# A change to a kernel

A Trainium2 kernel in raw Bass. Each change is traced through the code before it is run; then its result is given, and at the end why.

## The inputs

The reference program's inputs, by name, type and shape:

~~~text
L0_attn_x: float32 [8, 512, 128]
L0_ffn_weight: float32 [128, 128]
L1_attn_w_qkv: float32 [3072, 128]
L1_attn_w_out: float32 [128, 1024]
L1_attn_b_out: float32 [128]
L1_attn_ln_g: float32 [64]
L1_attn_ln_b: float32 [64]
L1_attn_w1: float32 [16, 64]
L1_attn_b1: float32 [16]
L1_attn_w2: float32 [1, 16]
L1_attn_b2: float32 [1]
L1_ffn_attn_norm_w: float32 [128]
L1_ffn_ffn_norm_w: float32 [128]
L1_ffn_wq: float32 [128, 128]
L1_ffn_wk: float32 [32, 128]
L1_ffn_wv: float32 [32, 128]
L1_ffn_wo: float32 [128, 128]
L1_ffn_gate_w: float32 [8, 128]
L1_ffn_expert_w: float32 [8, 128, 128]
~~~

## The kernel

This version passes the check below. Parts that the changes do not touch are left out, as marked.

~~~python
import concourse.bass as bass
from concourse import mybir
from contextlib import ExitStack
FP32 = mybir.dt.float32
BF16 = mybir.dt.bfloat16
ALU = mybir.AluOpType
ACT = mybir.ActivationFunctionType
AX = mybir.AxisListType
B, S, D = 8, 512, 128
R = 4
SEG = 64
TILES = B * R
CT = 8
CHUNKS = TILES // CT
DH, HEADS = 64, 16
PROJ = 16
TOP_K = 32
LOWEST = -3e38
HD4, KV4, NE = 8, 4, 8
KVD = KV4 * HD4
VW = 32
QT = S // 128
SLOTS = 6
# ... lines 24 to 35 left out
    def sb(self, name, shape, dt=FP32):
        return self.ctx.enter_context(self.nc.sbuf_tensor(self.tag + name, shape, dt))
# ... lines 38 to 45 left out
    def sems(self, names):
        return {n: self.sem(n) for n in names.split()}
def dilated_and_ternary_phase(nc, top, dram):
    with ExitStack() as ctx:
        ph = Phase(nc, ctx, "a_")
        sm = ph.sems(
            "loaded_first loaded zeroed ones eps ident_bf "
            "tern_abs tern_scale tern_steps tern_low tern_full part1 rest1 part2 parts parts_psum parts_out "
            "mean_w mean_w_out centred_psum centred "
            "s1_stats s1_mv s1_std s1_rstd s1_norm s1_n s1_nT_psum s1_nT s1_scores s1_E s1_sum s1_sq s1_O s1_ostats s1_omv "
            "s1_var s1_ostd s1_orstd s1_x s1_shift "
# ... lines 57 to 64 left out
        X = [top.X[:, tiles[c], :] for c in chunks]
# ... lines 66 to 76 left out
        small = lambda name, *shape: [ph.sb(f"{name}{c}", [128, CT, *shape]) for c in chunks]
        st = {s: small(f"st_{s}", 6) for s in ("s1_", "s1_o", "s2_", "s2_o", "s3_", "s3_q")}
        mv = {s: small(f"mv_{s}", 2) for s in st}
# ... lines 80 to 88 left out
        rest = ph.sb("rest", [128, D])
        part = ph.sb("part", [128, 3, D], BF16)
# ... lines 91 to 116 left out
                def moments(src, c, s):
                    for t in range(CT):
                        last = nc.vector.bn_stats(st[s][c][:, t, :], src(t))
                    last.then_inc(sm[s + "stats"], 1)
                    dve.wait_ge(sm[s + "stats"], done[c])
                    for t in range(CT):
                        last = nc.vector.bn_aggr(mv[s][c][:, t, :], st[s][c][:, t, :])
                    last.then_inc(sm[s + "mv"], 1)
# ... lines 125 to 310 left out
                def by_channel(s, c):
                    act.wait_ge(sm[s + "T_psum"], done[c])
                    nc.scalar.activation(nT[c][:, :, :], PS[c][:, :, :], ACT.Copy).then_inc(sm[s + "T"], 1)
# ... lines 314 to 402 left out
                def mm(out, lhsT, rhs, start=True, stop=True):
                    return nc.tensor.matmul(out, lhsT, rhs, start=start, stop=stop)
# ... lines 405 to 421 left out
                def attended(c):
                    pe.wait_ge(sm["s1_E"], done[c])
                    for t in range(CT):
                        last = mm(PS[c][:, t, :], expS[c][:, t, :], n[c][:, t, :])
                    last.then_inc(sm["s1_O"], 1)
# ... lines 427 to 481 left out
def gated_attention_phase(nc, top, dram):
# ... lines 483 to 493 stand in the diff
        index8 = ph.sb("index8", [B, TOP_K], mybir.dt.uint32)
        index_f = ph.sb("index_f", [B, TOP_K])
# ... lines 496 to 498 left out
        wide_index = ph.sb("wide_index", [B, B, TOP_K])
        wide_gate = ph.sb("wide_gate", [B, B, TOP_K])
        one = ph.sb("one", [128, 2])
        tables = ph.sb("tables", [128, S + NQ])
# ... lines 503 to 512 left out
        QK = ph.sb("QK", [128, HEADS // 2, 2, B * TOP_K])
# ... lines 514 to 519 stand in the diff
        dY = ph.sb("dY", [B, D])
        yu = ph.sb("yu", [B, D])
        diag = [ph.sb(f"diag{Q}", [128, HEADS, TOP_K]) for Q in range(NQ)]
        dmax = [ph.sb(f"dmax{Q}", [128, HEADS]) for Q in range(NQ)]
# ... lines 524 to 530 stand in the diff
        place = lambda h: h % 2 * (HEADS // 2) + h // 2
# ... lines 532 to 534 left out
        with nc.Block() as block:
            @block.sync
            def _(sp):
                sp.dma_start(tables[:, :], dram["tables"]).then_inc(sm["tables"], 16)
                for Q in range(NQ):
                    sp.dma_start(weights[Q][:, D:2 * D + 4], dram["ident_less"]).then_inc(sm["tables2"], 16)
            @block.gpsimd
            def _(pool):
                nc.gpsimd.memset(one[:, :], 1.0).then_inc(sm["one"], 1)
                later = top.N3[:, TILES // 2:, :].rearrange("p (b r) d -> p b r d", r=R)
                nc.gpsimd.tensor_tensor(pairs[:, :, :, :], later[:, :, 0:2, :], later[:, :, 2:4, :], ALU.add)\
                    .then_inc(sm["pairs"], 1)
# ... lines 547 to 560 stand in the diff
                pool.wait_ge(sm["zeroed"], NQ)
                for Q in range(NQ):
                    pool.wait_ge(sm["turned"], Q + 1)
                    nc.gpsimd.tensor_copy(PT[Q][96:128, :, 96:128], turned[Q][96:128, :, :]).then_inc(sm["blocks_p"], 1)
            @block.vector
            def _(dve):
                dve.wait_ge(sm["scores_psum"], 1)
                nc.vector.tensor_copy(SC[0][:, :], P1[0:B, 0, :]).then_inc(sm["scores_row"], 1)
                dve.wait_ge(sm["scores_row"], 1)
                for t in range(TOP_K // 8):
                    src, best = SC[t % 3], slice(8 * t, 8 * t + 8)
# ... lines 572 to 580 left out
                nc.vector.tensor_copy(index_f[:, :], index8[:, :]).then_inc(sm["index_f"], 1)
# ... lines 582 to 586 left out
                nc.vector.tensor_tensor(row_at[:, :], P0[:, 2, 0:NQ], tables[:, S:S + NQ], ALU.add).then_inc(sm["rows"], 1)
                nc.vector.tensor_copy(token[:, :], P0[:, 2, 0:NQ]).then_inc(sm["place_out"], 1)
# ... lines 589 to 642 left out
                for Q in range(NQ):
# ... lines 644 to 656 left out
                    dve.wait_ge(sm["zeroed"], NQ)
                    dve.wait_ge(sm["turned"], Q + 1)
                    nc.vector.tensor_copy(PT[Q][0:32, :, 0:32], turned[Q][0:32, :, :]).then_inc(sm["blocks_d"], 1)
                for Q in range(NQ):
# ... lines 661 to 670 stand in the diff
                nc.scalar.activation(egate[:, :], top8[:, :], ACT.Exp, scale=-1.0).then_inc(sm["exp_gate"], 1)
                act.wait_ge(sm["qk_psum"], 2)
                nc.scalar.activation(QK[:, HALF:, :, :], P0[:, :, :].rearrange("p i (k t) -> p i k t", k=2), ACT.Copy)\
                    .then_inc(sm["qk_out_a"], 1)
                act.wait_ge(sm["v_psum"], 1)
# ... lines 676 to 695 left out
                act.wait_ge(sm["zeroed"], NQ)
                for Q in range(NQ):
                    act.wait_ge(sm["turned"], Q + 1)
                    for j in range(1, 3):
# ... lines 700 to 709 stand in the diff
                    return nc.tensor.matmul(out, lhsT, rhs, start=start, stop=stop)
                def keep_busy(bank, times):
                    for _ in range(times):
                        mm(bank[0:64, 0:3 * D], top.ident_bf[:, 0:64], top.ternT[:, :, :])
# ... lines 714 to 777 left out
                for k in range(2):
                    for i in range(HEADS // 2):
                        last = mm(P0[0:B, 3, 256 + D * k:256 + D * k + D], mv_[:, i, B * k:B * k + B], top.w_outT[:, i, :],
                                  i == 0, i == HEADS // 2 - 1)
# ... lines 782 to 788 stand in the diff
                    pe.wait_ge(sm["blocks_p"], Q + 1)
                    for h in range(HEADS):
                        rows = slice(DH * (h % 2), DH * (h % 2) + DH)
                        last = mm((P0, P1)[Q][rows, h // 8, 128 * (h // 2 % 4):128 * (h // 2 % 4) + 128],
                                  V[:, Q, DH * h:DH * h + DH], PT[Q][:, place(h), :])
                    last.then_inc(sm["O_psum"], 1)
# ... lines 795 to 808 stand in the diff
FILLS = [(k + j, f) for k in range(0, HEADS, 2) for f in range(3) for j in range(2)]
SPANS = (((3, 0),), ((2, 0),), ((1, 0), (0, 256)))
def scores(nc, top, dst, c, k, f):
    rows = slice(64 * (k % 2), 64 * (k % 2) + SLOTS * HD4)
# ... lines 813 to 815 left out
        last = nc.tensor.matmul(dst[:, at:at + w], top.Qs[c][rows, h % 8, 128 * q:128 * q + 128],
                                top.Ks[c][rows, h // 4 % 2, 0:w], start=True, stop=True)
# ... lines 818 to 821 left out
        last = nc.vector.tensor_tensor_reduce(
            out=junk[:, at:at + w], in0=src[:, at:at + w], in1=top.wide_mask[:, 512 - w:512], scale=1.0,
            scalar=LOWEST, op0=ALU.add, op1=ALU.max, accum_out=top.mx[c][:, q, ORDER[k]:ORDER[k] + 1])
    return last
def load_stack(sp, top, dram, b, u):
    c = b % 2
    sp.wait_ge(top.stored[b], 96)
    for a in range(2):
# ... lines 830 to 832 left out
        sp.dma_start(top.Ks[c][at, u:u + 1, :], dram["k_load"](b, 2 * a + u, 1))\
            .then_inc(top.stacks[c][u], 16)
# ... lines 835 to 842 stand in the diff
        aT = [ph.sb(f"aT{c}", [128, S]) for c in two]
        Qp, Kp = top.Qp, top.Kp
# ... lines 845 to 852 stand in the diff
        PT = [ph.ps(f"PT{c}", [128, S]) for c in two]
        PQ = [ph.ps(f"PQ{c}", [128, S]) for c in two]
        PK = [ph.ps(f"PK{c}", [128, S]) for c in two]
        X, N4 = top.X, top.N4
        TURNS = range(-1, B + 3)
        S_ring = [PY[k][:, :, :].rearrange("p r d -> p (r d)") for k in two]
        LAST = B - 1
# ... lines 860 to 862 left out
        with nc.Block() as block:
            @block.sync
            def _(sp):
                for n in batches:
                    c = n % 3
                    for slot, times, qpart, kpart in PAIRS:
                        sp.wait_ge(sm["q3"], n + 1)
                        sp.wait_ge(sm["k3"], n + 1)
                        sp.dma_start(dram["q_store"](n, slot, times), Qp[c][:, qpart:qpart + times, :])\
                            .then_inc(top.stored[n], 16)
                        sp.dma_start(dram["k_store"](n, slot, times),
# ... lines 874 to 891 stand in the diff
                    pool.wait_ge(sm["q2"], n + 1)
# ... lines 893 to 935 stand in the diff
                    dve.wait_ge(sm["rstd"], n + 1)
                    dve.wait_ge(sm["x_mv"], n + 1)
                    nc.vector.scalar_tensor_tensor(out=nb[n][:, :], in0=x_mv[n][:, :, 0], scalar=-1.0,
                                                   in1=rs[n][:, 1, :], op0=ALU.mult, op1=ALU.mult)\
                        .then_inc(sm["norm"], 1)
# ... lines 941 to 947 left out
                def values(n):
                    dve.wait_ge(sm["v_psum"], n + 1)
                    nc.vector.tensor_copy(top.V4[:, R * n:R * n + R, :, 0:HD4],
                                          PT[n % 2][:, 0:R * KVD].rearrange("p (t g d) -> p t g d", t=R, g=KV4))\
                        .then_inc(sm["v_ready"], 1)
                def maxima_ahead(first, end):
                    for i in range(first, end):
                        k, f = FILLS[i]
# ... lines 956 to 976 stand in the diff
                    if turn - 1 in batches:
                        rests(turn - 1)
                    if turn - 1 == LAST:
# ... lines 980 to 982 left out
            def _(act):
                def normalise(n):
                    act.wait_ge(sm["norm"], n + 1)
                    wait(act, sm["aT_psum"], n - 1)
                    for t in range(R):
# ... lines 988 to 997 stand in the diff
                    nc.scalar.activation(std[n][:, 1, :], x_mv[n][:, :, 1], ACT.Sqrt, scale=1.0 + RMS_EPS,
                                         bias=rms_bias[:, :]).then_inc(sm["std"], 1)
                def by_channel(n):
                    act.wait_ge(sm["aT_psum"], n + 1)
                    wait(act, sm["v_psum"], n - 1)
                    nc.scalar.activation(aT[n % 2][:, :], PT[n % 2][:, :], ACT.Copy).then_inc(sm["aT"], 1)
                def first_parts(n):
                    if n >= 3:
                        act.wait_ge(top.stored[n - 3], 96)
                    for part, ps, s0, s1 in ((Kp, PK[n % 2][0:KVD, :], "k_psum", "k1"),
# ... lines 1008 to 1025 stand in the diff
                        deviations_x(turn)
                    if turn - 1 in batches:
                        first_parts(turn - 1)
            @block.tensor
            def _(pe):
                def mm(out, lhsT, rhs, start=True, stop=True):
                    return nc.tensor.matmul(out, lhsT, rhs, start=start, stop=stop)
                def keep_busy(n, times):
# ... lines 1034 to 1039 stand in the diff
                        mm(PY[n % 2][:, r, :], top.selT[n // 4][rows, 128 * r:128 * r + 128],
                           top.Y[n // 4][rows, :], True, False)
                        last = mm(PY[n % 2][:, r, :], top.first_row[rows, :], top.yU[n // 4][rows, :], False, True)
                    last.then_inc(sm["y_psum"], 1)
                def by_channel(n):
                    pe.wait_ge(sm["a"], n + 1)
                    wait(pe, sm["v_ready"], n - 1)
                    at = PT[n % 2][:, :].rearrange("c (p r) -> c r p", r=R)
                    for r in range(R):
                        last = nc.tensor.transpose(at[:, r, :], a[n % 2][:, r, :], top.ident[:, :])
                    last.then_inc(sm["aT_psum"], 1)
# ... lines 1051 to 1060 left out
                def scores_ahead(first, end):
                    for i in range(first, end):
# ... lines 1063 to 1065 left out
                        if i < 2:
                            pe.wait_ge(sm["x"], LAST + i)
# ... lines 1068 to 1070 left out
                for turn in TURNS:
# ... lines 1072 to 1080 stand in the diff
                scores_ahead(2, 5)
                project(LAST)
# ... lines 1083 to 1087 left out
    sm, best, logit, index, pick = top.moe, top.best[c], top.logit[c], top.index[c], top.pick[c]
# ... lines 1089 to 1093 left out
        last = nc.vector.max(best[:, t, :], logit[:, t, :])
# ... lines 1095 to 1098 left out
        last = nc.vector.max_index(index[:, t, :], best[:, t, :], logit[:, t, :])
# ... lines 1100 to 1104 left out
        last = nc.vector.tensor_tensor(
            pick[:, j, :, :], wide(top.indexf[c][:, :, j], NE),
            top.iota[:, 0:NE].rearrange("p (o e) -> p o e", o=1).broadcast_to([128, CT, NE]), ALU.is_equal)
    last.then_inc(sm["pick1"], 1)
def weigh(nc, dve, top, c):
    sm, w, pick = top.moe, top.w[c], top.pick[c]
# ... lines 1111 to 1130 left out
        last = nc.tensor.transpose(PA[:, t, :], src[:, t, :], top.ident[:, :])
# ... lines 1132 to 1136 left out
        last = nc.tensor.matmul(PA[:, t, :], lhsT, top.wo4T[:, :], start=True, stop=True)
# ... lines 1138 to 1141 left out
        last = nc.tensor.matmul(logits[:, NE * t:NE * t + NE], top.oT[c][:, t // 4, 128 * (t % 4):128 * (t % 4) + 128],
                                top.gate_expT[:, 0:NE], start=True, stop=True)
# ... lines 1144 to 1148 left out
        last = nc.tensor.matmul(dst[:, a, :], tokens, top.gate_expT[:, NE + 512 * a:NE + 512 * a + 512], start=True, stop=True)
# ... lines 1150 to 1152 left out
        ph = Phase(nc, ctx, "d_")
        sm = ph.sems("part1 rest1 part2 rest2 parts mT_psum mT ST P masked PV O_sb O_T O_raw rden O_tok half_power")
        two = range(2)
# ... lines 1156 to 1160 left out
        Qs, Ks, stacks = top.Qs, top.Ks, top.stacks
        mx, S_made, S_max = top.mx, top.scores["S"], top.scores["S_max"]
        rest = [ph.sb(f"rest{c}", [128, 2, QT, HEADS]) for c in two]
# ... lines 1164 to 1166 left out
        OT = [ph.sb(f"OT{k}", [128, S]) for k in two]
# ... lines 1168 to 1395 left out
                def mm(out, lhsT, rhs, start=True, stop=True):
                    return nc.tensor.matmul(out, lhsT, rhs, start=start, stop=stop)
# ... lines 1398 to 1484 left out
def experts_phase(nc, top, dram, out):
    with ExitStack() as ctx:
        ph = Phase(nc, ctx, "e_")
        sm = ph.sems("sq exp_psum scaled_d scaled_a halved summed total stats mv var dev rstd shift norm y y_own out stored")
        early = top.moe
        chunks = range(CHUNKS)
        two = range(2)
        small = lambda name, *shape, dt=FP32: [ph.sb(f"{name}{c}", [128, *shape], dt) for c in chunks]
        oT = top.oT
        hT = oT
        moe = small("moe", CT, D)
        rs, std = (small(name, CT) for name in ("rs", "std"))
        comb = top.comb
        st, mv = small("st", CT, 6), small("mv", CT, 2)
        PART = NE // 2
        T = [ph.sb(f"T{k}", [128, PART, D]) for k in range(4)]
        RING = 3
        PE_ = [t[:, :, :].rearrange("p a (e d) -> p (a e) d", d=D) for t in (*top.pT, ph.ps("PE", [128, 2, 512]))]
        PA = ph.ps("PA", [128, CT, D])
# ... lines 1504 to 1509 stand in the diff
        O4 = [top.O4[:, CT * c:CT * c + CT, :] for c in chunks]
        HEAD_AT = {2: 2, 3: 12}
        PE_STEPS = {0: "attention_by_channel", 3: "project", 6: "h_by_channel", 9: "gate"}
# ... lines 1513 to 1519 stand in the diff
        def group_due(u, step):
            g, off = divmod(u - GROUP_TURNS[step], HALF)
            return [g] if off == 0 and 0 <= g < GROUPS else []
        with nc.Block() as block:
            @block.sync
            def _(sp):
                for g in range(GROUPS):
                    sp.wait_ge(sm["out"], g + 1)
                    sp.dma_start(out[:, HALF * g:HALF * g + HALF, :], by_group(moe, g)).then_inc(sm["stored"], 16)
# ... lines 1529 to 1538 stand in the diff
                        .then_inc(early["ms"], 1)
# ... lines 1540 to 1542 left out
                def deviation(g):
                    pool.wait_ge(sm["mv"], g + 1)
                    nc.gpsimd.tensor_scalar(by_group(std, g), by_group(mv, g)[:, :, 1], 1.0, LN_EPS, ALU.mult, ALU.add)\
                        .then_inc(sm["var"], 1)
                    pool.wait_ge(sm["var"], g + 1)
                    nc.gpsimd.tensor_tensor(by_group(rs, g), by_group(std, g), top.half_power[:, 0:HALF], ALU.pow)\
                        .then_inc(sm["rstd"], 1)
                for u in TURNS:
# ... lines 1551 to 1559 left out
                    for step, c in due(u, POOL_STEPS):
# ... lines 1561 to 1571 stand in the diff
                    dve.wait_ge(early["proj"], c + 1)
# ... lines 1573 to 1582 left out
                def total(g):
                    dve.wait_ge(sm["summed"], HALF * g + HALF)
                    nc.vector.tensor_tensor(by_group(h, g), by_group(h, g), by_group(moe, g), ALU.add)\
                        .then_inc(sm["total"], 1)
                    dve.wait_ge(sm["total"], g + 1)
                    for t in range(HALF):
                        last = nc.vector.bn_stats(by_group(st, g)[:, t, :], by_group(h, g)[:, t, :])
                    last.then_inc(sm["stats"], 1)
                    dve.wait_ge(sm["stats"], g + 1)
                    for t in range(HALF):
# ... lines 1593 to 1600 stand in the diff
                                                   in1=by_group(rs, g), op0=ALU.mult, op1=ALU.mult)\
                        .then_inc(sm["shift"], 1)
# ... lines 1603 to 1608 stand in the diff
                    dve.wait_ge(sm["norm"], g + 1)
# ... lines 1610 to 1616 left out
                for u in TURNS:
                    if 0 <= u < TILES:
                        scale_tile(u)
                    for step, c in due(u, DVE_STEPS):
                        if step == "residual":
                            residual(c)
                        if step == "choose":
# ... lines 1624 to 1636 stand in the diff
                    act.wait_ge(early["oT_psum"], c + 1)
                    nc.scalar.activation(oT[c][:, :, :], by_batch(PA[:, :, :]), ACT.Copy).then_inc(early["oT"], 1)
                def h_by_channel(c):
                    act.wait_ge(early["hT_psum"], c + 1)
                    nc.scalar.activation(hT[c][:, :, :], by_batch(PA[:, :, :]), ACT.Copy).then_inc(early["hT"], 1)
                def mean_square(c):
                    act.wait_ge(early["h"], c + 1)
                    for t in range(CT):
# ... lines 1645 to 1653 stand in the diff
                    act.wait_ge(sm["norm"], g + 1)
                    for t in range(2 if g == LAST else HALF):
                        last = nc.scalar.activation(y[:, t, :], y[:, t, :], ACT.Identity,
                                                    bias=shift[:, t:t + 1], scale=rstd[:, t:t + 1])
                    last.then_inc(sm["y"], 1)
                for u in TURNS:
# ... lines 1660 to 1669 left out
                    for step, c in due(u, ACT_STEPS):
# ... lines 1671 to 1676 left out
                        if step == "exp_difference":
# ... lines 1678 to 1688 stand in the diff
                    return nc.tensor.matmul(out_, lhsT, rhs, start=start, stop=stop)
# ... lines 1690 to 1712 left out
def sandwich(nc, dram, out):
    with ExitStack() as ctx:
        top = Phase(nc, ctx)
        top.X = top.sb("X", [128, TILES, D])
        top.N3 = top.sb("N3", [128, TILES, D])
        top.N4 = top.N3
        top.V4 = top.sb("V4", [128, TILES, KV4, VW])
        top.shift = top.sb("shift", [128, TILES])
        top.O4 = top.sb("O4", [128, TILES, D])
        top.Qs = [top.sb(f"Qs{c}", [128, HEADS // 2, S], BF16) for c in range(2)]
        top.Ks = [top.sb(f"Ks{c}", [128, KV4 // 2, S], BF16) for c in range(2)]
        top.Qp = [top.sb(f"Qp{c}", [128, 3, S], BF16) for c in range(3)]
        top.Kp = [top.sb(f"Kp{c}", [KVD, 3, S], BF16) for c in range(3)]
        top.half_power = top.sb("half_power", [128, CT])
        top.scores = top.sems("mask_wide S S_max")
        top.rows_stored = top.sem("rows_stored")
        top.stored = [top.sem(f"stored{n}") for n in range(B)]
        top.moe = top.sems("oT_psum oT proj h squared sq ms rrms hT_psum hT logits scale best diff index picks pick1 ediff wden "
                           "w1 w2 comb0 comb0b comb")
        small = lambda name, *shape, dt=FP32: [top.sb(f"{name}{c}", [128, CT, *shape], dt) for c in range(CHUNKS)]
        top.sq, top.ms, top.rr = (small(name) for name in ("sq", "ms", "rr"))
        top.best, top.logit, top.index = small("best", 8), small("logit", NE), small("index", 8, dt=mybir.dt.uint32)
        top.indexf, top.comb = small("indexf", 2), small("comb", NE)
        top.pick = [top.sb(f"pick{c}", [128, 2, CT, NE]) for c in range(CHUNKS)]
        top.w = [top.sb(f"weights{c}", [128, 4, CT]) for c in range(CHUNKS)]
        top.stacks = [[top.sem(f"stacks{c}{u}") for u in range(2)] for c in range(2)]
# ... lines 1739 to 1764 left out
        top.wide_mask, top.masked_S = spare[:, 0, :], [spare[:, 1 + k, :] for k in range(3)]
# ... lines 1766 to 1771 stand in the diff
        top.gate_expT = top.sb("gate_expT", [128, NE + NE * D])
# ... lines 1773 to 1841 left out
~~~

## The check

Each version is built for the chip and then run in the instruction-level simulator with its race detector on. The run must end, and the outputs must be finite and agree with the reference within bounds. A version can fail by a data race, a semaphore race, a deadlock, NaN or inf, wrong values, a read of memory that it has not written, or a refusal by the build. The simulator fills memory that was never written with NaN and refuses most reads of bytes that still belong to an earlier tile.

## Change 1, to the kernel above

~~~diff
--- before.py
+++ after.py
@@ -483,11 +483,11 @@
     with ExitStack() as ctx:
         ph = Phase(nc, ctx, "b_")
         sm = ph.sems(
-            "scores_psum scores_row top8 index8 replaced zeroed one pairs quads tables tables2 index_f wide_index place_psum rows place_out "
+            "scores_psum scores_row top8 index8 replaced zeroed v4_zeroed one pairs quads tables tables2 index_f wide_index place_psum rows place_out "
             "exp_gate gate_den gate wide_gate gate_psum gate_col weights selT total_psum others gather_psum gq bars gathered "
             "qk_psum qk_out qk_out_a v_psum v_out v_out_a c_psum c_out yuc_psum yu_copy yu dy "
             "dots_psum diag_d diag_a dmax dmax0 centred probs em dsum den rden probs_n turned blocks_d blocks_a blocks_p "
-            "O_psum O_out O_out_a Y_psum Y")
+            "O_psum O_out O_out_a Y_psum yU_psum yU y_full y_stats y_mv y_std y_rstd y_norm")
         NQ = TILES // 16
         SC = [ph.sb(f"SC{j}", [B, S]) for j in range(3)]
         top8 = ph.sb("top8", [B, TOP_K])
@@ -514,6 +514,8 @@
         V = ph.sb("V", [128, NQ, HEADS * DH])
         mv_ = ph.sb("meanv", [128, HEADS // 2, 2 * B])
         yy = ph.sb("yy", [B, 2, D])
+        y_st, y_mv = ph.sb("y_st", [128, 2, 6]), ph.sb("y_mv", [128, 2, 2])
+        y_std, y_rs = ph.sb("y_std", [128, 2]), ph.sb("y_rs", [128, 2])
         pairs = ph.sb("pairs", [128, B // 2, 2, D])
         quads = ph.sb("quads", [128, B // 2, D])
         turned = [ph.sb(f"turned{Q}", [128, HEADS, TOP_K]) for Q in range(NQ)]
@@ -524,7 +526,7 @@
         em = [ph.sb(f"em{Q}", [128, HEADS]) for Q in range(NQ)]
         dsum = [ph.sb(f"dsum{Q}", [128, HEADS]) for Q in range(NQ)]
         PT = [top.O4[:, HEADS * Q:HEADS * Q + HEADS, :] for Q in range(NQ)]
-        OT = [ph.sb(f"OT{Q}", [128, HEADS // 2, 128]) for Q in range(NQ)]
+        OT = [pairs[:, :, :, :].rearrange("p b k d -> p (b k) d"), ph.sb("OT1", [128, HEADS // 2, 128])]
         P0 = ph.ps("P0", [128, 4, 512])
         P1 = ph.ps("P1", [128, 4, 512])
         HALF = HEADS // 4
@@ -547,14 +549,20 @@
                 pool.wait_ge(sm["pairs"], 1)
                 nc.gpsimd.tensor_tensor(quads[:, :, :], pairs[:, :, 0, :], pairs[:, :, 1, :], ALU.add)\
                     .then_inc(sm["quads"], 1)
+                for Q in range(NQ):
+                    nc.gpsimd.memset(PT[Q][:, :, :], 0.0).then_inc(sm["zeroed"], 1)
                 pool.wait_ge(top.rows_stored, 16 * CHUNKS)
                 pool.wait_ge(sm["rows"], 1)
                 for Q in range(NQ):
                     nc.gpsimd.indirect_dma_start(G[Q][:, :], None, dram["rows"],
                                                  bass.IndirectOffsetOnAxis(ap=row_at[:, Q:Q + 1], axis=0))\
                         .then_inc(rows_in[Q], 16)
-                for Q in range(NQ):
-                    nc.gpsimd.memset(PT[Q][:, :, :], 0.0).then_inc(sm["zeroed"], 1)
+                for c in range(2):
+                    nc.gpsimd.memset(top.Ks[c][:, :, :], -1.0)
+                nc.gpsimd.memset(top.V4[:, :, :, HD4:VW], 0.0).then_inc(sm["v4_zeroed"], 1)
+                pool.wait_ge(sm["v4_zeroed"], 1)
+                nc.gpsimd.memset(top.V4[:, :, :, HD4:HD4 + 1], 1.0).then_inc(sm["v4_zeroed"], 1)
+                pool.wait_ge(sm["v4_zeroed"], 2)
                 pool.wait_ge(sm["yu_copy"], 1)
                 nc.gpsimd.tensor_tensor(yu[:, :], yy[:, 0, :], top.b_out[:, :], ALU.add).then_inc(sm["yu"], 1)
                 nc.gpsimd.tensor_tensor(dY[:, :], yy[:, 1, :], yy[:, 0, :], ALU.subtract).then_inc(sm["dy"], 1)
@@ -661,10 +669,33 @@
                     dve.wait_ge(sm["O_psum"], Q + 1)
                     nc.vector.tensor_copy(OT[Q][:, 0:HALF, :], (P0, P1)[Q][:, 0, :].rearrange("p (i t) -> p i t", t=128))\
                         .then_inc(sm["O_out"], 1)
+                    if Q == 0:
+                        dve.wait_ge(sm["yU_psum"], 1)
+                        for j in range(NQ):
+                            last = nc.vector.tensor_copy(top.yU[j][:, :], (P0, P1)[j][:, 2, D:2 * D])
+                        last.then_inc(sm["yU"], 1)
+                        dve.wait_ge(sm["yU"], 1)
+                        nc.vector.bn_stats(y_st[:, 1, :], top.yU[0][:, :]).then_inc(sm["y_stats"], 1)
                 for Q in range(NQ):
                     dve.wait_ge(sm["Y_psum"], Q + 1)
-                    nc.vector.tensor_copy(top.Y[Q][:, :], (P0, P1)[Q][:, 2, 0:D])
-                    nc.vector.tensor_copy(top.yU[Q][:, :], (P0, P1)[Q][:, 2, D:2 * D]).then_inc(sm["Y"], 1)
+                    nc.vector.tensor_tensor(top.Y_full[Q][:, :], (P0, P1)[Q][:, 2, 0:D], top.yU[Q][:, :], ALU.add)\
+                        .then_inc(sm["y_full"], 1)
+                    if Q == 0:
+                        dve.wait_ge(sm["y_full"], 1)
+                        nc.vector.bn_stats(y_st[:, 0, :], top.Y_full[0][:, :]).then_inc(sm["y_stats"], 1)
+                        dve.wait_ge(sm["y_stats"], 2)
+                        for j in range(2):
+                            last = nc.vector.bn_aggr(y_mv[:, j, :], y_st[:, j, :])
+                        last.then_inc(sm["y_mv"], 1)
+                        dve.wait_ge(sm["y_std"], 1)
+                        nc.vector.reciprocal(y_rs[:, :], y_std[:, :]).then_inc(sm["y_rstd"], 1)
+                        dve.wait_ge(sm["y_rstd"], 1)
+                        for j, row in enumerate((top.Y_full[0], top.yU[0])):
+                            last = nc.vector.tensor_scalar(row[:, :], row[:, :], y_mv[:, j, 0:1], y_rs[:, j:j + 1],
+                                                           ALU.subtract, ALU.mult)
+                        last.then_inc(sm["y_norm"], 1)
+                        dve.wait_ge(sm["y_norm"], 1)
+                        nc.vector.tensor_tensor(top.Y[0][:, :], top.Y_full[0][:, :], top.yU[0][:, :], ALU.subtract)
             @block.scalar
             def _(act):
                 act.wait_ge(sm["top8"], TOP_K // 8)
@@ -700,10 +731,13 @@
                         rows = slice(32 * j, 32 * j + 32)
                         last = nc.scalar.activation(PT[Q][rows, :, rows], turned[Q][rows, :, :], ACT.Copy)
                     last.then_inc(sm["blocks_a"], 1)
+                nc.scalar.activation(y_rs[:, 0:1], top.eps[:, :], ACT.Sqrt)
                 for Q in range(NQ):
                     act.wait_ge(sm["O_psum"], Q + 1)
                     nc.scalar.activation(OT[Q][:, HALF:, :], (P0, P1)[Q][:, 1, :].rearrange("p (i t) -> p i t", t=128),
                                          ACT.Copy).then_inc(sm["O_out_a"], 1)
+                act.wait_ge(sm["y_mv"], 1)
+                nc.scalar.activation(y_std[:, :], y_mv[:, :, 1], ACT.Sqrt, bias=top.eps[:, :]).then_inc(sm["y_std"], 1)
             @block.tensor
             def _(pe):
                 def mm(out, lhsT, rhs, start=True, stop=True):
@@ -782,7 +816,15 @@
                 last.then_inc(sm["yuc_psum"], 1)
                 pe.wait_ge(sm["diag_d"], NQ)
                 pe.wait_ge(sm["diag_a"], NQ)
-                keep_busy(P1[:, 3, :], 10)
+                keep_busy(P1[:, 3, :], 4)
+                pe.wait_ge(sm["yu"], 1)
+                pe.wait_ge(sm["dy"], 1)
+                for Q in range(NQ):
+                    y = (P0, P1)[Q][:, 2, :]
+                    last = mm(y[:, D:2 * D], top.batch_rows[:, Q, :], yu[:, :])
+                last.then_inc(sm["yU_psum"], 1)
+                for Q in range(NQ):
+                    mm((P0, P1)[Q][:, 2, 0:D], top.batch_rows[:, Q, :], dY[:, :], True, False)
                 for Q in range(NQ):
                     pe.wait_ge(sm["blocks_d"], Q + 1)
                     pe.wait_ge(sm["blocks_a"], Q + 1)
@@ -795,14 +837,10 @@
                 for Q in range(NQ):
                     pe.wait_ge(sm["O_out"], Q + 1)
                     pe.wait_ge(sm["O_out_a"], Q + 1)
-                    if Q == 0:
-                        pe.wait_ge(sm["yu"], 1)
-                        pe.wait_ge(sm["dy"], 1)
                     y = (P0, P1)[Q][:, 2, :]
                     for i in range(HEADS // 2):
-                        mm(y[:, 0:D], OT[Q][:, i, :], top.w_outT[:, i, :], i == 0, False)
-                    mm(y[:, 0:D], top.batch_rows[:, Q, :], dY[:, :], False, True)
-                    mm(y[:, D:2 * D], top.batch_rows[:, Q, :], yu[:, :]).then_inc(sm["Y_psum"], 1)
+                        last = mm(y[:, 0:D], OT[Q][:, i, :], top.w_outT[:, i, :], False, i == HEADS // 2 - 1)
+                    last.then_inc(sm["Y_psum"], 1)
         ph.close()
 AHEAD = 24
 ORDER = [8 * a + i for i in range(HEADS // 2) for a in range(2)]
@@ -835,8 +873,8 @@
 def projection_phase(nc, top, dram):
     with ExitStack() as ctx:
         ph = Phase(nc, ctx, "c_")
-        sm = ph.sems("rms_bias y_psum y_stats y_mv y_std y_rstd x y_shift shift x_stats x_mv std rstd norm a n4 aT_psum aT "
-                     "q_psum k_psum v_psum q1 k1 qr kr q2 k2 q3 k3 v_ready zeroed ones")
+        sm = ph.sems("rms_bias y_stats y_mv y_std y_rstd y_norm y_rows y_psum x x_stats x_mv std rstd norm a n4 aT_psum aT "
+                     "q_psum k_psum v_psum q1 k1 qr kr q2 k2 q3 k3 v_ready")
         batches = range(B)
         two, three = range(2), range(3)
         a = [ph.sb(f"a{c}", [128, R, D]) for c in two]
@@ -845,8 +883,9 @@
         Qr = [ph.sb(f"Qr{c}", [128, S]) for c in two]
         Kr = [ph.sb(f"Kr{c}", [KVD, S]) for c in two]
         small = lambda name, *shape: [ph.sb(f"{name}{n}", [128, *shape]) for n in batches]
-        y_st, x_st, y_mv, x_mv = small("y_st", R, 6), small("x_st", R, 6), small("y_mv", R, 2), small("x_mv", R, 2)
-        y_std, y_rs, y_sh, nb = (small(name, R) for name in ("y_std", "y_rs", "y_sh", "nb"))
+        x_st, x_mv, nb = small("x_st", R, 6), small("x_mv", R, 2), small("nb", R)
+        y_st, y_mv = ph.sb("y_st", [128, 2, 6]), ph.sb("y_mv", [128, 2, 2])
+        y_std, y_rs = ph.sb("y_std", [128, 2]), ph.sb("y_rs", [128, 2])
         std, rs = small("std", 2, R), small("rs", 2, R)
         rms_bias = ph.sb("rms_bias", [128, 1])
         PY = [ph.ps(f"PY{c}", [128, R, D]) for c in two]
@@ -874,18 +913,13 @@
                                      Kp[c][:, kpart:kpart + 1, :].broadcast_to([KVD, times, S]))\
                             .then_inc(top.stored[n], 16)
                     if n in (1, 2):
-                        sp.wait_ge(sm["ones"], 2)
                         for u in two:
                             load_stack(sp, top, dram, n - 1, u)
             @block.gpsimd
             def _(pool):
-                def normed(n):
-                    pool.wait_ge(sm["norm"], n + 1)
-                    for t in range(R):
-                        last = nc.gpsimd.tensor_scalar(N4[:, R * n + t, :], X[:, R * n + t, :], x_mv[n][:, t, 0:1],
-                                                       rs[n][:, 0, t:t + 1], ALU.subtract, ALU.mult)
-                    last.then_inc(sm["n4"], 1)
-                def third_parts(n):
+                def other_parts(n):
+                    pool.wait_ge(sm["kr"], n + 1)
+                    nc.gpsimd.tensor_copy(Kp[n % 3][:, 1, :], Kr[n % 2][:, :]).then_inc(sm["k2"], 1)
                     pool.wait_ge(sm["k2"], n + 1)
                     nc.gpsimd.tensor_tensor(Kp[n % 3][:, 2, :], Kr[n % 2][:, :], Kp[n % 3][:, 1, :], ALU.subtract)\
                         .then_inc(sm["k3"], 1)
@@ -893,43 +927,48 @@
                     nc.gpsimd.tensor_tensor(Qp[n % 3][:, 2, :], Qr[n % 2][:, :], Qp[n % 3][:, 1, :], ALU.subtract)\
                         .then_inc(sm["q3"], 1)
                 nc.gpsimd.memset(rms_bias[:, :], RMS_EPS * LN_EPS).then_inc(sm["rms_bias"], 1)
-                for c in two:
-                    nc.gpsimd.memset(top.Ks[c][:, :, :], -1.0).then_inc(sm["ones"], 1)
-                nc.gpsimd.memset(top.V4[:, :, :, HD4:VW], 0.0).then_inc(sm["zeroed"], 1)
-                pool.wait_ge(sm["zeroed"], 1)
-                nc.gpsimd.memset(top.V4[:, :, :, HD4:HD4 + 1], 1.0).then_inc(sm["zeroed"], 1)
                 for turn in TURNS:
                     if turn - 2 in batches:
-                        third_parts(turn - 2)
-                    if turn - 1 in batches:
-                        normed(turn - 1)
+                        other_parts(turn - 2)
             @block.vector
             def _(dve):
-                def stats(src, st, mv, n, s):
+                def normalise_rows():
+                    for j, row in enumerate((top.Y_full[1], top.yU[1])):
+                        last = nc.vector.bn_stats(y_st[:, j, :], row[:, :])
+                    last.then_inc(sm["y_stats"], 1)
+                    dve.wait_ge(sm["y_stats"], 1)
+                    for j in two:
+                        last = nc.vector.bn_aggr(y_mv[:, j, :], y_st[:, j, :])
+                    last.then_inc(sm["y_mv"], 1)
+                    dve.wait_ge(sm["y_std"], 1)
+                    nc.vector.reciprocal(y_rs[:, :], y_std[:, :]).then_inc(sm["y_rstd"], 1)
+                    dve.wait_ge(sm["y_rstd"], 1)
+                    for j, row in enumerate((top.Y_full[1], top.yU[1])):
+                        last = nc.vector.tensor_scalar(row[:, :], row[:, :], y_mv[:, j, 0:1], y_rs[:, j:j + 1],
+                                                       ALU.subtract, ALU.mult)
+                    last.then_inc(sm["y_norm"], 1)
+                    dve.wait_ge(sm["y_norm"], 1)
+                    nc.vector.tensor_tensor(top.Y[1][:, :], top.Y_full[1][:, :], top.yU[1][:, :], ALU.subtract)\
+                        .then_inc(sm["y_rows"], 1)
+                def attended(n):
+                    dve.wait_ge(sm["y_psum"], n + 1)
+                    nc.vector.tensor_tensor(X[:, R * n:R * n + R, :], PY[n % 2][:, :, :], X[:, R * n:R * n + R, :],
+                                            ALU.add).then_inc(sm["x"], 1)
+                def moments(n):
+                    dve.wait_ge(sm["x"], n + 1)
                     for t in range(R):
-                        last = nc.vector.bn_stats(st[n][:, t, :], src(t))
-                    last.then_inc(sm[s + "stats"], 1)
-                    dve.wait_ge(sm[s + "stats"], n + 1)
+                        last = nc.vector.bn_stats(x_st[n][:, t, :], X[:, R * n + t, :])
+                    last.then_inc(sm["x_stats"], 1)
+                    dve.wait_ge(sm["x_stats"], n + 1)
                     for t in range(R):
-                        last = nc.vector.bn_aggr(mv[n][:, t, :], st[n][:, t, :])
-                    last.then_inc(sm[s + "mv"], 1)
-                def attended(n):
-                    dve.wait_ge(sm["y_std"], n + 1)
-                    nc.vector.reciprocal(y_rs[n][:, :], y_std[n][:, :]).then_inc(sm["y_rstd"], 1)
-                    dve.wait_ge(sm["y_rstd"], n + 1)
+                        last = nc.vector.bn_aggr(x_mv[n][:, t, :], x_st[n][:, t, :])
+                    last.then_inc(sm["x_mv"], 1)
+                def normed(n):
+                    dve.wait_ge(sm["norm"], n + 1)
                     for t in range(R):
-                        last = nc.vector.scalar_tensor_tensor(
-                            out=X[:, R * n + t, :], in0=PY[n % 2][:, t, :], scalar=y_rs[n][:, t:t + 1],
-                            in1=X[:, R * n + t, :], op0=ALU.mult, op1=ALU.add)
-                    last.then_inc(sm["x"], 1)
-                def shifts(n):
-                    dve.wait_ge(sm["y_mv"], n + 1)
-                    nc.vector.scalar_tensor_tensor(out=y_sh[n][:, :], in0=y_mv[n][:, :, 0], scalar=-1.0,
-                                                   in1=y_rs[n][:, :], op0=ALU.mult, op1=ALU.mult)\
-                        .then_inc(sm["y_shift"], 1)
-                    dve.wait_ge(sm["y_shift"], n + 1)
-                    nc.vector.tensor_tensor(top.shift[:, R * n:R * n + R], top.shift[:, R * n:R * n + R], y_sh[n][:, :],
-                                            ALU.add).then_inc(sm["shift"], 1)
+                        last = nc.vector.tensor_scalar(N4[:, R * n + t, :], X[:, R * n + t, :], x_mv[n][:, t, 0:1],
+                                                       rs[n][:, 0, t:t + 1], ALU.subtract, ALU.mult)
+                    last.then_inc(sm["n4"], 1)
                 def norm_scalars(n):
                     dve.wait_ge(sm["std"], n + 1)
                     nc.vector.reciprocal(rs[n][:, :, :], std[n][:, :, :]).then_inc(sm["rstd"], 1)
@@ -956,21 +995,19 @@
                         dve.wait_ge(top.scores["S"], i + 1)
                         row_maxima(nc, top, S_ring[i % 2], top.masked_S[i % 3], 0, k, f)\
                             .then_inc(top.scores["S_max"], 1)
-                dve.wait_ge(sm["zeroed"], 2)
+                normalise_rows()
                 nc.vector.memset(top.wide_mask[:, 0:384], 0.0)
                 nc.vector.tensor_copy(top.wide_mask[:, 384:512], top.mask_bf[:, :]).then_inc(top.scores["mask_wide"], 1)
                 dve.wait_ge(top.scores["mask_wide"], 1)
                 for turn in TURNS:
-                    if turn in batches:
-                        dve.wait_ge(sm["y_psum"], turn + 1)
-                        stats(lambda t: PY[turn % 2][:, t, :], y_st, y_mv, turn, "y_")
                     if turn - 2 in batches:
                         values(turn - 2)
                     if turn in batches:
                         attended(turn)
-                        dve.wait_ge(sm["x"], turn + 1)
-                        stats(lambda t: X[:, R * turn + t, :], x_st, x_mv, turn, "x_")
-                        shifts(turn)
+                        moments(turn)
+                    if turn - 1 in batches:
+                        normed(turn - 1)
+                    if turn in batches:
                         norm_scalars(turn)
                     if turn - 1 == LAST:
                         maxima_ahead(0, 6)
@@ -988,10 +1025,6 @@
                         last = nc.scalar.activation(a[n % 2][:, t, :], X[:, R * n + t, :], ACT.Identity,
                                                     bias=nb[n][:, t:t + 1], scale=rs[n][:, 1, t:t + 1])
                     last.then_inc(sm["a"], 1)
-                def deviation_y(n):
-                    act.wait_ge(sm["y_mv"], n + 1)
-                    nc.scalar.activation(y_std[n][:, :], y_mv[n][:, :, 1], ACT.Sqrt, bias=top.eps[:, :])\
-                        .then_inc(sm["y_std"], 1)
                 def deviations_x(n):
                     act.wait_ge(sm["x_mv"], n + 1)
                     nc.scalar.activation(std[n][:, 0, :], x_mv[n][:, :, 1], ACT.Sqrt, bias=top.eps[:, :])
@@ -1008,18 +1041,17 @@
                                              (Qp, PQ[n % 2][:, :], "q_psum", "q1")):
                         act.wait_ge(sm[s0], n + 1)
                         nc.scalar.activation(part[n % 3][:, 0, :], ps, ACT.Copy).then_inc(sm[s1], 1)
-                def second_parts(n):
-                    for part, rest, sr, s2 in ((Kp, Kr, "kr", "k2"), (Qp, Qr, "qr", "q2")):
-                        act.wait_ge(sm[sr], n + 1)
-                        nc.scalar.activation(part[n % 3][:, 1, :], rest[n % 2][:, :], ACT.Copy).then_inc(sm[s2], 1)
+                def second_part(n):
+                    act.wait_ge(sm["qr"], n + 1)
+                    nc.scalar.activation(Qp[n % 3][:, 1, :], Qr[n % 2][:, :], ACT.Copy).then_inc(sm["q2"], 1)
+                act.wait_ge(sm["y_mv"], 1)
+                nc.scalar.activation(y_std[:, :], y_mv[:, :, 1], ACT.Sqrt, bias=top.eps[:, :]).then_inc(sm["y_std"], 1)
                 act.wait_ge(sm["rms_bias"], 1)
                 for turn in TURNS:
                     if turn - 1 in batches:
                         normalise(turn - 1)
-                    if turn in batches:
-                        deviation_y(turn)
                     if turn - 2 in batches:
-                        second_parts(turn - 2)
+                        second_part(turn - 2)
                     if turn - 1 in batches:
                         by_channel(turn - 1)
                     if turn in batches:
@@ -1034,6 +1066,8 @@
                     for _ in range(times):
                         mm(PK[n % 2][64:128, 0:3 * D], top.ident_bf[:, 0:64], top.ternT[:, :, :])
                 def attended(n):
+                    if n >= 4:
+                        pe.wait_ge(sm["y_rows"], 1)
                     wait(pe, sm["x"], n - 1)
                     rows = slice(TOP_K * (n % 4), TOP_K * (n % 4) + TOP_K)
                     for r in range(R):
@@ -1072,9 +1106,9 @@
                     if turn + 1 in batches:
                         attended(turn + 1)
                     if turn - 1 in batches[:LAST]:
+                        keep_busy(turn - 1, 4 if turn > 1 else 12)
+                        by_channel(turn - 1)
                         keep_busy(turn - 1, 4)
-                        by_channel(turn - 1)
-                        keep_busy(turn - 1, 6)
                         project(turn - 1)
                 scores_ahead(0, 2)
                 by_channel(LAST)
@@ -1504,6 +1538,7 @@
         HALF = CT // 2
         GROUPS = TILES // HALF
         LAST = GROUPS - 1
+        ROOT_FROM = LAST - 1
         by_group = lambda name_per_chunk, g: name_per_chunk[g // 2][:, HALF * (g % 2):HALF * (g % 2) + HALF]
         X = [top.X[:, CT * c:CT * c + CT, :] for c in chunks]
         h = [top.N4[:, CT * c:CT * c + CT, :] for c in chunks]
@@ -1513,7 +1548,7 @@
         DVE_STEPS = {3: "residual", 8: "choose", 11: "weigh"}
         ACT_STEPS = {0: "attention_by_channel", 4: "mean_square", 6: "h_by_channel", 10: "exp_difference"}
         POOL_STEPS = {5: "inverse_root"}
-        GROUP_TURNS = {"total": 5, "deviation": 7, "scalars": 9, "normalise": 11, "finish": 13}
+        GROUP_TURNS = {"total": 5, "deviation": 7, "scalars": 9, "normalise": 11, "add_x": 12}
         TURNS = range(TILES + 10)
         def due(u, steps):
             return [(steps[u - at], c) for c, at in HEAD_AT.items() if u - at in steps]
@@ -1529,10 +1564,6 @@
                 sp.wait_ge(sm["stored"], 16 * GROUPS)
             @block.gpsimd
             def _(pool):
-                def finish(g):
-                    pool.wait_ge(sm["y"], g + 1)
-                    nc.gpsimd.tensor_tensor(by_group(moe, g), by_group(h, g), by_group(X, g), ALU.add)\
-                        .then_inc(sm["out"], 1)
                 def inverse_root(c):
                     pool.wait_ge(sm["sq"], c - EARLY + 1)
                     nc.gpsimd.tensor_scalar(top.ms[c][:, :], top.sq[c][:, :], 1.0 / D, RMS_EPS, ALU.mult, ALU.add)\
@@ -1561,11 +1592,8 @@
                         if step == "inverse_root":
                             inverse_root(c)
                     for g in group_due(u, "deviation"):
-                        if g < LAST:
+                        if g < ROOT_FROM:
                             deviation(g)
-                    for g in group_due(u, "finish"):
-                        if g < LAST:
-                            finish(g)
             @block.vector
             def _(dve):
                 def residual(c):
@@ -1593,8 +1621,8 @@
                         last = nc.vector.bn_aggr(by_group(mv, g)[:, t, :], by_group(st, g)[:, t, :])
                     last.then_inc(sm["mv"], 1)
                 def scalars(g):
-                    if g == LAST:
-                        dve.wait_ge(sm["dev"], 1)
+                    if g >= ROOT_FROM:
+                        dve.wait_ge(sm["dev"], g - ROOT_FROM + 1)
                         nc.vector.reciprocal(by_group(rs, g), by_group(std, g)).then_inc(sm["rstd"], 1)
                     dve.wait_ge(sm["rstd"], g + 1)
                     nc.vector.scalar_tensor_tensor(out=by_group(std, g), in0=by_group(mv, g)[:, :, 0], scalar=-1.0,
@@ -1603,6 +1631,10 @@
                     dve.wait_ge(sm["shift"], g + 1)
                     nc.vector.tensor_tensor(by_group(std, g), by_group(std, g),
                                             top.shift[:, HALF * g:HALF * g + HALF], ALU.add).then_inc(sm["norm"], 1)
+                def add_x(g):
+                    dve.wait_ge(sm["y"], g + 1)
+                    nc.vector.tensor_tensor(by_group(moe, g), by_group(h, g), by_group(X, g), ALU.add)\
+                        .then_inc(sm["out"], 1)
                 def finish_last():
                     g = LAST
                     y, rstd, shift = by_group(h, g), by_group(rs, g), by_group(std, g)
@@ -1624,13 +1656,15 @@
                             choose(nc, dve, top, c, PA[:, 0, 0:CT * NE].rearrange("p (t e) -> p t e", e=NE))
                         if step == "weigh":
                             weigh(nc, dve, top, c)
-                    for g in group_due(u, "total"):
-                        total(g)
+                    for g in group_due(u, "add_x"):
+                        if g < LAST:
+                            add_x(g)
                     for g in group_due(u, "scalars"):
                         scalars(g)
                         if g == LAST:
-                            dve.wait_ge(sm["out"], LAST)
                             finish_last()
+                    for g in group_due(u, "total"):
+                        total(g)
             @block.scalar
             def _(act):
                 def attention_by_channel(c):
@@ -1645,9 +1679,9 @@
                         last = nc.scalar.activation(moe[c][:, t, :], h[c][:, t, :], ACT.Square,
                                                     accum_out=top.sq[c][:, t:t + 1])
                     last.then_inc(sm["sq"], 1)
-                def deviation_last():
-                    act.wait_ge(sm["mv"], LAST + 1)
-                    nc.scalar.activation(by_group(std, LAST), by_group(mv, LAST)[:, :, 1], ACT.Sqrt, bias=top.eps[:, :])\
+                def deviation(g):
+                    act.wait_ge(sm["mv"], g + 1)
+                    nc.scalar.activation(by_group(std, g), by_group(mv, g)[:, :, 1], ACT.Sqrt, bias=top.eps[:, :])\
                         .then_inc(sm["dev"], 1)
                 def normalise(g):
                     y, rstd, shift = by_group(h, g), by_group(rs, g), by_group(std, g)
@@ -1678,11 +1712,11 @@
                             exp_difference(nc, act, top, c)
                             if c == CHUNKS - 1:
                                 nc.scalar.activation(std[c][:, 0:1], top.eps[:, :], ACT.Sqrt)
-                    for g in group_due(u, "deviation"):
-                        if g == LAST:
-                            deviation_last()
                     for g in group_due(u, "normalise"):
                         normalise(g)
+                    for g in group_due(u, "deviation"):
+                        if g >= ROOT_FROM:
+                            deviation(g)
             @block.tensor
             def _(pe):
                 def mm(out_, lhsT, rhs, start=True, stop=True):
@@ -1766,6 +1800,7 @@
         top.selT = [top.sb(f"selT{Q}", [128, S]) for Q in range(2)]
         top.Y = [top.sb(f"Y{Q}", [128, D]) for Q in range(2)]
         top.yU = [top.sb(f"yU{Q}", [128, D]) for Q in range(2)]
+        top.Y_full = [top.sb(f"Y_full{Q}", [128, D]) for Q in range(2)]
         top.qkv4T = top.sb("qkv4T", [128, D + 2 * KVD])
         top.wq4T, top.wk4T, top.wv4T = (top.qkv4T[:, 0:D], top.qkv4T[:, D:D + KVD], top.qkv4T[:, D + KVD:D + 2 * KVD])
         top.wo4T = top.sb("wo4T", [128, D])
~~~

### Trace

1. The diff, hunk by hunk.
- Phase b semaphores: `v4_zeroed` and `yU_psum` to `y_norm` added, `Y` removed. New tiles `y_st`, `y_mv`, `y_std`, `y_rs`.
- `OT[0]` becomes a view of `pairs`.
- Pool: the `PT` memsets move before the gathers; the `Ks` and `V4` memsets arrive from phase c.
- DVE: copies `yU` out of bank 2 of P0 and P1 early, builds `Y_full`, normalises the rows of Q=0, writes `top.Y[0]`.
- ACT: a Sqrt into `y_rs[:, 0:1]`, and the `y_std` Sqrt.
- PE: the `yu` and `dY` matmuls move ahead of the O matmuls; the `OT` matmuls all have start False.
- Phase c: `normalise_rows` for Q=1; `normed` moves to DVE; the `k2` copy moves to Pool; `shifts` and `deviation_y` go; PE waits on `y_rows`.
- Phase e: `finish` on Pool becomes `add_x` on DVE; `ROOT_FROM`; order inside a turn changes.
- `top.Y_full` is allocated.

2. Constants. TILES = 32, NQ = 2, D = 128, HALF = 4 in phase b. `P0` and `P1` are `[128, 4, 512]` fp32, so each index of the middle axis is one 2 KiB bank. `y[:, 0:D]` is bytes 0 to 511 of bank 2 and `y[:, D:2 * D]` is bytes 512 to 1023 of the same bank, on all 128 partitions.

3. PE order on bank 2. First the two `mm(y[:, D:2 * D], top.batch_rows[:, Q, :], yu[:, :])`, for P0 and P1. `last.then_inc(sm["yU_psum"], 1)` sits on the second. The Trainium skill, "PSUM — Partial Sum Buffer", states that matmuls start and complete in program order, so one increment covers both. Next, with no wait between, `mm((P0, P1)[Q][:, 2, 0:D], top.batch_rows[:, Q, :], dY[:, :], True, False)` for Q = 0, 1. These two carry no increment. Then the O matmuls, `O_psum` reaching 1 and 2. Last, for Q=0 after `O_out` ≥ 1 and `O_out_a` ≥ 1, eight matmuls into P0 bank 2, and for Q=1 after both reach 2, eight into P1 bank 2.

4. Written-bits. The `dY` matmul with start True clears the bits of bank 2 and sets those of columns 0 to 127. The `yu` data in columns 128 to 255 stays, with clear bits, and remains readable. The O matmuls go to bank `h // 8`, that is 0 or 1, and `keep_busy` to P1 bank 3, so no start touches bank 2 before the `OT` matmuls accumulate with start False. The sum in columns 0 to 127 is right.

5. DVE read of `yU` against the `dY` matmuls. DVE order for Q=0: `dve.wait_ge(sm["O_psum"], 1)`, the copy into `OT[0]` that increments `O_out`, `dve.wait_ge(sm["yU_psum"], 1)`, then copies of `(P0, P1)[j][:, 2, D:2 * D]`. Is the read ordered after the `dY` writes to the same banks, which follow the `yU_psum` increment? The earlier `O_psum` ≥ 1 wait is met by a matmul later than both `dY` matmuls, so that pair is ordered.

6. The same read against the `OT` matmuls. `O_out` reaches 1 on the `OT[0]` copy, which stands before the `yU` copies in the DVE stream. PE needs only `O_out` ≥ 1 and `O_out_a` ≥ 1 to start `mm(y[:, 0:D], OT[0][:, i, :], ...)` into P0 bank 2. No printed PE line waits on `sm["yU"]`; its only printed wait is on DVE. So the DVE read of P0 bank 2, columns 128 to 255, and the PE writes to P0 bank 2, columns 0 to 127, have no semaphore between them in either direction. The same PSUM page states that two engines on one bank and quadrant collide even at disjoint columns, and that the guard must be per bank and quadrant. Both accesses span all four quadrants. This is an unordered pair on one bank, present on every schedule.

How close in time: PE also has the sixteen O matmuls of Q=1 before it in its queue, so the DVE copy may often finish first. That is timing; nothing orders it. In the old code both reads came after `Y_psum`, with PE finished on that bank.

7. P1 bank 2. The j=1 copy precedes `dve.wait_ge(sm["yU"], 1)`, which precedes the `OT[1]` copy that brings `O_out` to 2. PE's `OT[1]` matmuls write P1 bank 2 only after that, which closes this side. The `Y_full[Q]` reads wait on `Y_psum` ≥ Q + 1, after the last write to that bank.

8. The ACT Sqrt into `y_rs[:, 0:1]`. It has no increment, and DVE later writes `y_rs` by `reciprocal` after `y_std` ≥ 1. That increment comes from a later ACT instruction on a queue that the PSUM page calls strict FIFO; three activations and waits lie between. This closes if a later increment on ACT covers the earlier write, a smaller risk than step 6. `top.eps` comes from phase a.

9. The phase b chain. `y_stats` is 1 after the `yU` statistics and 2 after `Y_full[0]`; `dve.wait_ge(sm["y_stats"], 2)` covers both. `y_mv`, `y_std`, `y_rstd`, `y_norm` each go 0 to 1 with a wait before use. ACT waits on `y_mv` after both its `O_out_a` increments, so no cycle forms. `top.Y[0]` and `Y_full[1]` are read only in phase c; the lines of `ph.close()` are left out.

10. `OT[0]` over `pairs`. Shape `[128, 4, 2, 128]` flattens to `[128, 8, 128]`, as needed. The printed reader of `pairs` increments `quads`; the consumer of `quads` is left out, so the order to the `OT[0]` writes is not traced. The `PT` memsets precede the waits on `zeroed` as before, and nothing printed in phase b touches `Ks` or `V4` otherwise.

11. Values. Old form: X gains PY·rstd and `shift` gains −mean·rstd. New form: rows are normalised first, `Y = norm(Y_full) − norm(yU)`, and PY = selT·Y + first_row·yU gives a normalised row per token when the selection is one-hot. The mean is then inside X, which matches dropping `shifts`. The filling of `selT` is left out.

12. Phase c. `attended(4)` on PE waits on `y_rows` before reading `Y[1]` and `yU[1]`. `normed(n)` waits on `norm` ≥ n + 1, incremented in the previous turn. Pool's `k2` copy waits on `kr` and is followed by `pool.wait_ge(sm["k2"], n + 1)`. `rests` is left out, so the reuse of `Kr[n % 2]` is not traced.

13. Phase e. GROUPS = 8, LAST = 7, ROOT_FROM = 6, TURNS 0 to 41. Pool brings `rstd` to 6 for g = 0 to 5; DVE adds 7 after `dev` ≥ 1 and 8 after `dev` ≥ 2, and has itself waited for 6 in `scalars(5)`. `scalars(g)` falls at u = 9 + 4g, `add_x(g)` at 12 + 4g, `total(g)` at 5 + 4g. `add_x(6)` at 36 precedes `finish_last` at 37 on DVE, so `out` counts in order without the removed wait. `deviation(6)` at 31 needs `total(6)` at 29; `normalise(6)` at 35 needs `scalars(6)` at 33. No cycle appears.

14. Weighing. Semaphore counts agree, accumulation is right and no deadlock shows. The fault that stands is step 6: the DVE copy out of P0 bank 2 against the PE accumulation into that bank, released by `O_out` before the copy is done. The doubt is whether the detector flags disjoint columns of one bank when the two do not overlap in simulated time; if it does not, a pass is likely. The forecast is a data race as a PSUM bank conflict in phase b.

Verdict before the run: it fails with a data race (chance of passing: 36 in 100).

### Result

The version failed with a data race.

~~~text
PsumBankConflict: PSUM bank conflict (core 0): PE WRITE(b_P0) and the earlier DVE READ(b_P0) both use PSUM bank 2, partitions 0-31, and nothing orders them: the earlier instruction is DVE instruction #643 and engine PE is only synchronized with DVE instructions through #642.
Prior Instruction I-1768 : DVE TensorCopy wait:S[b_yU_psum]>=1 out=[dt.float32@yU0_set:[[128, 128], [1, 128]]] in=[dt.float32@b_P0_set+1152:[[2048, 128], [1, 128]]] 
Current Instruction I-2015 :  PE Matmult wait:S[b_O_out_a]>=1 out=[dt.float32@b_P0_set+1024:[[2048, 128], [1, 128]]] in=[dt.float32@w_outT_set:[[1024, 128], [1, 128]], dt.float32@b_pairs_set:[[1024, 128], [1, 128]]] start_tensor_calc=False stop_tensor_calc=False tile_size=(128, 128) tile_position=(0, 0) 
~~~

## Trying a fix

Step 6 found this fault. DVE #643 is its `yU` copy from `b_P0` bank 2 (+1152); the PE matmul at +1024 waits only on `O_out_a` and `O_out`, covering DVE through #642. PE must also wait for `yU`, whose increment follows both bank 2 copies.

~~~diff
--- before.py
+++ after.py
@@ -838,4 +838,5 @@
                     pe.wait_ge(sm["O_out"], Q + 1)
                     pe.wait_ge(sm["O_out_a"], Q + 1)
+                    pe.wait_ge(sm["yU"], 1)
                     y = (P0, P1)[Q][:, 2, :]
                     for i in range(HEADS // 2):
~~~

The `yU` increment sits on the second DVE copy, so the wait orders both bank reads before the accumulation. DVE needs only `O_psum` at 1 and `yU_psum`, both issued earlier by PE, so no cycle forms. No space is added. The remaining risk is a later fault hidden by this one, such as reuse of `Kr` or order around `y_rs`; the printed counts there look sound, so a pass is more likely than not. Chance of passing: 80 in 100.

The patched version passed the check.

The run confirms that the missing order on bank 2 was the only fault the check reports; the patched version was not run on a chip. The wait cures the fault. At Q = 1 it adds nothing, since `O_out` at 2 already follows `yU`. It gives up the overlap of the `OT[0]` matmuls with the `yU` copies, the P1 copy included. Moving the `OT[0]` copy, with its `O_out` increment, behind the `yU` copies is another place to mend.

## Why change 1 failed

The deciding rule comes from the Trainium skill, "PSUM — Partial Sum Buffer": two engines must be kept apart per bank and 32-partition quadrant, even at disjoint columns. In the kernel before the change both DVE reads of that bank stood behind `dve.wait_ge(sm["Y_psum"], Q + 1)`, after PE's last write there.

On a chip (not run), an overlap of the two would raise `PSUM_COLLISION` and can give the reader wrong data, by that page; whether they overlap depends on timing.

The trace in hindsight. Step 6 decided it, and steps 5 and 7 hold beside it. One count is false: step 8 puts three activations between the Sqrt into `y_rs[:, 0:1]` and the one into `y_std`, where the code has two activations (NQ = 2) and three waits; its conclusion does not depend on it. The result settles the doubt of step 14: the detector flags disjoint columns of one bank on missing order alone. The lesser risk of step 8 stands unchanged in the patched version, so the checker accepts it; on a chip it is not run. Steps 9 to 12 rested in part on left-out lines (`ph.close()`, the consumer of `quads`, `selT`, `rests`), and step 13 on the left-out rest of `finish_last`, with its `out` increment; the check of the patched version raises no objection there.

To carry over. When a PSUM read is moved ahead of the matmuls that still write the same bank and quadrant, check that PE waits, directly or through another engine, on a semaphore incremented by that read or by a later compute instruction or drain of the reader, even if the columns are disjoint. An increment on the instruction just before the read does not cover it.
